# Moving the layer-norm application from ScalarE to VectorE with per-half signalling, and reordering VectorE's prologue

A Trainium2 kernel in raw Bass, reviewed for correctness before it was run.

## The reference

~~~python
import numpy as np
import jax
import jax.numpy as jnp
def _softmax(x, axis=-1):
    return jax.nn.softmax(x, axis=axis)
def _gelu(x):
    return jax.nn.gelu(x, approximate=True)
def _silu(x):
    return jax.nn.silu(x)
def _sigmoid(x):
    return jax.nn.sigmoid(x)
def _layernorm(x, axis=-1, eps=1e-05):
    m = jnp.mean(x, axis=axis, keepdims=True)
    v = jnp.var(x, axis=axis, keepdims=True)
    return (x - m) / jnp.sqrt(v + eps)
def _scatter_add(tgt, idx, src, axis=0):
    return tgt.at[idx].add(src)
def _segment_sum(src, seg, n):
    return jax.ops.segment_sum(src, seg, n)
kernel_name = 'mk_flamingo_gated_d1_seqx_r8_09de60'
def setup_inputs(seed: int=0):
    np.random.seed(seed)
    _w = jnp.asarray
    def _rec_inputs():
        import jax
        import jax.numpy as jnp
        _rk = jax.random.key(seed)
        x = -0.000125 + 0.9999 * jax.random.normal(jax.random.fold_in(_rk, 1), (8, 256, 256), jnp.float32)
        _lenS = 256 - jax.random.randint(jax.random.fold_in(_rk, 7), (8,), 0, max(1, 256 // 4) + 1, jnp.int32)
        _lenS2 = 64 - jax.random.randint(jax.random.fold_in(_rk, 8), (8,), 0, max(1, 64 // 4) + 1, jnp.int32)
        _ctx_2048P = jax.random.normal(jax.random.fold_in(_rk, 11), (8, 16, 256), jnp.float32)
        _ctx_2048c = jax.random.dirichlet(jax.random.fold_in(_rk, 511), 0.3 * jnp.ones((16,), jnp.float32), (8, 64))
        _ctx_2048t = jnp.einsum('bsk,bkd->bsd', _ctx_2048c, _ctx_2048P)
        _ctx_2048t = _ctx_2048t * jax.lax.rsqrt(jnp.mean(jnp.square(_ctx_2048t)) + 1e-12) * 0.953939
        ctx_2048 = 0.00222621 + 0.99962 * (_ctx_2048t + 0.3 * jax.random.normal(jax.random.fold_in(_rk, 611), (8, 64, 256), jnp.float32))
        itok_Sx4_0_63 = jax.random.randint(jax.random.fold_in(_rk, 12), (256, 4), 0, 64, jnp.int32)
        _g = jax.random.normal(jax.random.fold_in(_rk, 9001), (2, 1), jnp.float32)
        _g = jnp.sign(_g) * jnp.maximum(jnp.abs(_g), 1.0) + (_g == 0) * 1.0
        g_xattn = _g[0]
        g_ffn = _g[1]
        return (x, ctx_2048, itok_Sx4_0_63, g_xattn, g_ffn)
    x, ctx_2048, itok_Sx4_0_63, g_xattn, g_ffn = _rec_inputs()
    def _L0_xattn_setup():
        import math
        import jax, jax.numpy as jnp
        import numpy as np
        B, S, D, N, K, TOPK = (4, 512, 256, 64, 4, 2)
        key = jax.random.key(seed)
        k0, k1, k2, k3, k4 = jax.random.split(key, 5)
        token_states = jax.random.normal(k0, (B, S, D), dtype=jnp.float32)
        set_states = jax.random.normal(k1, (B, N, D), dtype=jnp.float32)
        desc_router = jax.random.normal(k2, (N, D), dtype=jnp.float32)
        token_to_sets = jax.random.randint(k3, (S, K), 0, N)
        bound = 1.0 / math.sqrt(D)
        W_q = jax.random.uniform(k4, (D, D), jnp.float32, -bound, bound)
        b_q = jnp.zeros((D,), jnp.float32)
        return {'token_states': token_states, 'set_states': set_states, 'desc_router': desc_router, 'W_q': W_q, 'b_q': b_q, 'token_to_sets': token_to_sets}
    _L0_xattn_all = _L0_xattn_setup()
    _L0_xattn_in = {k: v for k, v in _L0_xattn_all.items() if k in ('desc_router', 'W_q', 'b_q')}
    del _L0_xattn_all
    def _L0_ffn_setup():
        import jax, jax.numpy as jnp
        import numpy as np
        BLOCK_SIZE = 32
        HIDDEN_SIZE = 256
        MLP_DIM = 2048
        NVFP4_LUT = jnp.array([0.0, 0.5, 1.0, 1.5, 2.0, 3.0, 4.0, 6.0, 0.0, -0.5, -1.0, -1.5, -2.0, -3.0, -4.0, -6.0], dtype=jnp.float32)
        def dequant_nvfp4(W_packed, scales, block=BLOCK_SIZE):
            N = W_packed.shape[0]
            low = W_packed & 15
            high = W_packed >> 4 & 15
            idx = jnp.stack([low, high], axis=-1).reshape(N, -1)
            vals = NVFP4_LUT[idx]
            K = vals.shape[1]
            vals = vals.reshape(N, K // block, block) * scales[:, :, None]
            return vals.reshape(N, K)
        key = jax.random.key(seed)
        ks = jax.random.split(key, 7)
        x = jax.random.normal(ks[0], (4, 32, HIDDEN_SIZE), dtype=jnp.float32)
        gate_W_packed = jax.random.randint(ks[1], (MLP_DIM, HIDDEN_SIZE // 2), 0, 32, dtype=jnp.int32)
        gate_scales = jax.random.uniform(ks[2], (MLP_DIM, HIDDEN_SIZE // BLOCK_SIZE), dtype=jnp.float32) * 0.1 + 0.001
        up_W_packed = jax.random.randint(ks[3], (MLP_DIM, HIDDEN_SIZE // 2), 0, 32, dtype=jnp.int32)
        up_scales = jax.random.uniform(ks[4], (MLP_DIM, HIDDEN_SIZE // BLOCK_SIZE), dtype=jnp.float32) * 0.1 + 0.001
        down_W_packed = jax.random.randint(ks[5], (HIDDEN_SIZE, MLP_DIM // 2), 0, 32, dtype=jnp.int32)
        down_scales = jax.random.uniform(ks[6], (HIDDEN_SIZE, MLP_DIM // BLOCK_SIZE), dtype=jnp.float32) * 0.1 + 0.001
        return {'x': x, 'gate_W_packed': gate_W_packed, 'gate_scales': gate_scales, 'up_W_packed': up_W_packed, 'up_scales': up_scales, 'down_W_packed': down_W_packed, 'down_scales': down_scales}
    _L0_ffn_all = _L0_ffn_setup()
    _L0_ffn_in = {k: v for k, v in _L0_ffn_all.items() if k in ('gate_W_packed', 'gate_scales', 'up_W_packed', 'up_scales', 'down_W_packed', 'down_scales')}
    del _L0_ffn_all
    return {'x': x, 'ctx_2048': ctx_2048, 'itok_Sx4_0_63': itok_Sx4_0_63, 'g_xattn': g_xattn, 'g_ffn': g_ffn, 'L0_xattn_desc_router': _L0_xattn_in['desc_router'], 'L0_xattn_W_q': _L0_xattn_in['W_q'], 'L0_xattn_b_q': _L0_xattn_in['b_q'], 'L0_ffn_gate_W_packed': _L0_ffn_in['gate_W_packed'], 'L0_ffn_gate_scales': _L0_ffn_in['gate_scales'], 'L0_ffn_up_W_packed': _L0_ffn_in['up_W_packed'], 'L0_ffn_up_scales': _L0_ffn_in['up_scales'], 'L0_ffn_down_W_packed': _L0_ffn_in['down_W_packed'], 'L0_ffn_down_scales': _L0_ffn_in['down_scales']}
def reference(x, ctx_2048, itok_Sx4_0_63, g_xattn, g_ffn, L0_xattn_desc_router, L0_xattn_W_q, L0_xattn_b_q, L0_ffn_gate_W_packed, L0_ffn_gate_scales, L0_ffn_up_W_packed, L0_ffn_up_scales, L0_ffn_down_W_packed, L0_ffn_down_scales):
    import jax
    import jax.numpy as jnp
    def _L0_xattn_ref(token_states, set_states, desc_router, W_q, b_q, token_to_sets):
        import math
        import jax, jax.numpy as jnp
        import numpy as np
        B, S, D, N, K, TOPK = (4, 512, 256, 64, 4, 2)
        batch, seq_len, d = token_states.shape
        num_sets = set_states.shape[1]
        scale = 1.0 / math.sqrt(d)
        q = jnp.einsum('bsd,ed->bse', token_states, W_q) + b_q
        scores = jnp.einsum('bse,ne->bsn', q, desc_router) * scale
        valid = token_to_sets >= 0
        mask = ((token_to_sets[:, :, None] == jnp.arange(num_sets)[None, None, :]) & valid[:, :, None]).any(axis=1)
        neg_inf = jnp.array(-jnp.inf, scores.dtype)
        scores = jnp.where(mask[None, :, :], scores, neg_inf)
        topk_vals, topk_idx = jax.lax.top_k(scores, TOPK)
        b_i = jnp.arange(batch)[:, None, None]
        s_i = jnp.arange(seq_len)[None, :, None]
        scores = jnp.full_like(scores, neg_inf).at[b_i, s_i, topk_idx].set(topk_vals)
        weights = jax.nn.softmax(scores, axis=-1)
        return jnp.einsum('bsn,bnd->bsd', weights, set_states)
    def _L0_ffn_ref(x, gate_W_packed, gate_scales, up_W_packed, up_scales, down_W_packed, down_scales):
        import jax, jax.numpy as jnp
        import numpy as np
        BLOCK_SIZE = 32
        HIDDEN_SIZE = 256
        MLP_DIM = 2048
        NVFP4_LUT = jnp.array([0.0, 0.5, 1.0, 1.5, 2.0, 3.0, 4.0, 6.0, 0.0, -0.5, -1.0, -1.5, -2.0, -3.0, -4.0, -6.0], dtype=jnp.float32)
        def dequant_nvfp4(W_packed, scales, block=BLOCK_SIZE):
            N = W_packed.shape[0]
            low = W_packed & 15
            high = W_packed >> 4 & 15
            idx = jnp.stack([low, high], axis=-1).reshape(N, -1)
            vals = NVFP4_LUT[idx]
            K = vals.shape[1]
            vals = vals.reshape(N, K // block, block) * scales[:, :, None]
            return vals.reshape(N, K)
        B, S, H = x.shape
        xt = x.reshape(B * S, H)
        Wg = dequant_nvfp4(gate_W_packed, gate_scales)
        Wu = dequant_nvfp4(up_W_packed, up_scales)
        Wd = dequant_nvfp4(down_W_packed, down_scales)
        gate = jnp.einsum('th,nh->tn', xt, Wg)
        up = jnp.einsum('th,nh->tn', xt, Wu)
        gelu = jnp.tanh(0.7978845608028654 * (gate + 0.044715 * gate ** 3)) * gate * 0.5 + gate * 0.5
        inter = gelu * up
        out = jnp.einsum('tn,hn->th', inter, Wd)
        return out.reshape(B, S, H)
    x = x + jnp.tanh(g_xattn[0]) * _L0_xattn_ref(_layernorm(x, axis=-1), ctx_2048, L0_xattn_desc_router, L0_xattn_W_q, L0_xattn_b_q, itok_Sx4_0_63)
    x = x + jnp.tanh(g_ffn[0]) * _L0_ffn_ref(_layernorm(x, axis=-1), L0_ffn_gate_W_packed, L0_ffn_gate_scales, L0_ffn_up_W_packed, L0_ffn_up_scales, L0_ffn_down_W_packed, L0_ffn_down_scales)
    return x
_drawn_inputs = setup_inputs
def setup_inputs(seed=0):
    import zlib
    import numpy as np
    out = dict(_drawn_inputs(seed))
    spreads = {'L0_xattn_b_q': (0.0, 0.1)}
    factors = {}
    for name, (base, spread) in spreads.items():
        noise = np.random.default_rng([zlib.crc32(name.encode()), seed]).standard_normal(out[name].shape)
        drawn = base * np.exp(spread * noise) if base else spread * noise
        out[name] = jnp.asarray(drawn.astype(out[name].dtype))
    for name, factor in factors.items():
        out[name] = (out[name] * factor).astype(out[name].dtype)
    return out
~~~

## The kernel before

This version passed the check below.

Parts that the change does not touch are left out, as marked.

~~~python
from contextlib import ExitStack
import concourse.bass as bass
from concourse import mybir
ALU = mybir.AluOpType
ACT = mybir.ActivationFunctionType
F32 = mybir.dt.float32
F32R = mybir.dt.float32r
F16 = mybir.dt.float16
I32 = mybir.dt.int32
U32 = mybir.dt.uint32
U8 = mybir.dt.uint8
F8E5 = mybir.dt.float8e5
P = 128
LN_EPS = 1e-5
MASKED = -3.0e38
GELU_CUBIC = 0.044715
GELU_SCALE = 0.7978845608028654
LOW_NIBBLES = 0x0F0F0F0F
CODE_BITS = 0x8E8E8E8E - (1 << 32)
FP4_SHIFT = 16384.0
def build_program(
    nc: bass.Bass,
# ... lines 23 to 37 left out
):
    BATCH, SEQ, D = x.shape
    SETS = ctx_sets.shape[1]
    PICKS = token_sets.shape[1]
    MLP = gate_packed.shape[0]
    KT = D // P
    TILES = BATCH * SEQ // P
    CT = 4
    CHUNKS = TILES // CT
    TOK = CT * P
    HALVES = SEQ // P
    CB = CT // HALVES
    ST = HALVES * P
    UNITS = MLP // P
    CODES = 3 * D // 2
    WU = 3 * D
    BLK = 32
    SU = WU // BLK
    PG = 2
    PRING = 4
    RING = 2
    SCORE_SCALE = float(D) ** -0.5
    assert KT == 2 and HALVES == 2 and UNITS % RING == 0 and down_packed.shape[0] == D
    LEAD = 2
    DECODE_LEAD = 3
    COMPACT_LEAD = 4
    LAG = 2
    (STATS_1, CENTER_1, TURN_1, SCORE, WEIGH, SPREAD, TURN_PROBS, ATTEND, STATS_2, CENTER_2,
     TURN_2) = range(11)
    SEQ_BEGIN = (0, 4)
    AT_OUT = (12, 15)
# ... lines 69 to 71 left out
    with ExitStack() as stack:
        def sb(name, shape, dt=F32):
            return stack.enter_context(nc.sbuf_tensor(name, shape, dt))
        def psum(name, shape):
            return stack.enter_context(nc.psum_tensor(name, shape, F32))
        def sem(name):
            return stack.enter_context(nc.semaphore(name))
        x_sb = sb("x_sb", [P, TILES, D])
        ctx_sb = sb("ctx_sb", [SETS, BATCH, D])
        tok_sb = sb("tok_sb", [P, HALVES, PICKS], I32)
        router_sb = sb("router_sb", [SETS, D])
        bq_sb = sb("bq_sb", [P, KT])
        router_t = sb("router_t", [P, KT, SETS])
        score_w = sb("score_w", [P, KT, SETS])
        iota_i = sb("iota_i", [P, SETS], I32)
        iota_f = sb("iota_f", [P, SETS])
        allowed = sb("allowed", [P, HALVES, SETS])
        score_bias = sb("score_bias", [P, HALVES, SETS])
        gates_in = sb("gates_in", [P, 2])
        gates = sb("gates", [P, 2])
        half_gate = sb("half_gate", [P, 2])
        ident = sb("ident", [P, P])
        minus_half = sb("minus_half", [P, HALVES])
        stats = sb("stats", [P, CB, HALVES, 6])
        mean_var = sb("mean_var", [P, CB, HALVES, 2])
        var_eps = sb("var_eps", [P, CB, HALVES])
        rstd = sb("rstd", [P, CB, HALVES])
        shift = sb("shift", [P, CB, HALVES])
        normed = sb("normed", [P, CB, HALVES, D])
        ln1_t = sb("ln1_t", [P, CB, KT, ST])
        scores = sb("scores", [P, CB, HALVES, SETS])
        top8 = sb("top8", [P, CB, HALVES, 8])
        top8_at = sb("top8_at", [P, CB, HALVES, 8], U32)
        top2_at = sb("top2_at", [P, CB, HALVES, 2])
        lead = sb("lead", [P, CB, HALVES])
        lead_tanh = sb("lead_tanh", [P, CB, HALVES])
        w_first = sb("w_first", [P, CB, HALVES])
        w_second = sb("w_second", [P, CB, HALVES])
        probs_a = sb("probs_a", [P, HALVES, SETS])
        probs_b = sb("probs_b", [P, HALVES, SETS])
        probs = sb("probs", [P, CB, HALVES, SETS])
        probs_t = sb("probs_t", [SETS, CB, ST])
        out_t = sb("out_t", [P, KT, TOK])
# ... lines 115 to 152 left out
        router_turned = sem("router_turned")
        router_copied = sem("router_copied")
        score_w_done = sem("score_w_done")
        score_w_copied = sem("score_w_copied")
        gates_ready = sem("gates_ready")
        compacted = sem("compacted")
        lined_up = sem("lined_up")
        unpacked = sem("unpacked")
        scaled = sem("scaled")
        unit_turned = sem("unit_turned")
        hi_stored = sem("hi_stored")
        lo_stored = sem("lo_stored")
        attn = sem("attn")
        var_ready = sem("var_ready")
        rstd_ready = sem("rstd_ready")
        shift_ready = sem("shift_ready")
        normed_ready = sem("normed_ready")
        ln1_turned = sem("ln1_turned")
        ln1_copied = sem("ln1_copied")
        scores_done = sem("scores_done")
        scores_read = sem("scores_read")
        lead_ready = sem("lead_ready")
        lead_tanh_ready = sem("lead_tanh_ready")
        probs_ready = sem("probs_ready")
        probs_turned = sem("probs_turned")
        probs_copied = sem("probs_copied")
        attended = sem("attended")
        x_updated = sem("x_updated")
        ln2_turned = sem("ln2_turned")
        xt_hi_ready = sem("xt_hi_ready")
        xt_lo_ready = sem("xt_lo_ready")
# ... lines 184 to 197 left out
        def turned_unit(u):
            return (gate_ps, up_ps, misc_ps)[min(u, LEAD)]
        def next_sequences(c, n, stage):
            return [(c + 1) * CB + i for i in range(CB) if c + 1 < CHUNKS and n == SEQ_BEGIN[i] + stage]
        LN_COUNT = {(0, 0): 1, (1, 0): 2, (0, 1): 3, (1, 1): 4}
        for c in range(CHUNKS):
            for n in range(UNITS):
                for ln, stage in ((0, STATS_1), (1, STATS_2)):
                    for b in next_sequences(c, n, stage):
                        LN_COUNT[b, ln] = len(LN_COUNT) + 1
        block = stack.enter_context(nc.Block())
        @block.sync
        def _(sp):
            def load_x(b0, b1, done):
                t = slice(b0 * HALVES, b1 * HALVES)
                sp.dma_start(x_sb[:, t, :], x_v[:, t, :]).then_inc(done, 16)
            def load_packed(g):
                at = g * PG % PRING
                ring = slice(at, at + PG)
                units = slice(g * PG * P, (g + 1) * PG * P)
                if g * PG >= PRING:
                    sp.wait_ge(compacted, (g + 1) * PG - PRING)
                for m, src in ((0, gate_packed), (1, up_packed)):
                    sp.dma_start(packed[:, ring, m * P:(m + 1) * P],
                                 src[units, :].rearrange("(u p) j -> p u j", p=P)).then_inc(packed_loaded[g], 16)
                half = P // 2
                for a in range(KT):
# ... lines 225 to 227 left out
            def load_scales(u0, u1, done):
                rows = slice(u0 * P, u1 * P)
                for m, src in ((0, gate_scales), (1, up_scales)):
                    sp.dma_start(scales_sb[:, u0:u1, m * D // BLK:(m + 1) * D // BLK],
                                 src[rows, :].rearrange("(u p) b -> p u b", p=P)).then_inc(done, 16)
                q = P // BLK
                for a in range(KT):
# ... lines 235 to 254 left out
            for b in range(2 * CHUNKS):
                sp.wait_ge(out_ready, b + 1)
                t = slice(b * HALVES, (b + 1) * HALVES)
                sp.dma_start(out_v[:, t, :], x_sb[:, t, :]).then_inc(stored, 16)
            sp.wait_ge(stored, 16 * 2 * CHUNKS)
        @block.gpsimd
        def _(pool):
            pool.dma_start(tok_sb[:, :, :], token_sets.rearrange("(h p) k -> p h k", p=P)).then_inc(tokens_loaded, 16)
            pool.memset(ident[:, :], 0.0).then_inc(ident_made, 1)
            pool.iota(iota_i[:, :], [[1, SETS]], base=0, channel_multiplier=0).then_inc(iota_made, 1)
            pool.wait_ge(ident_made, 1)
            pool.affine_select(out=ident[:, :], in_=ident[:, :], compare_op=ALU.not_equal, fill=1.0, base=0,
                               pattern=[[-1, P]], channel_multiplier=1).then_inc(ident_made, 1)
            pool.memset(minus_half[:, :], -0.5).then_inc(minus_half_made, 1)
            pool.wait_ge(mask_made, 1)
            pool.tensor_tensor(hits[:, 0:2], hits[:, 0:2], hits[:, 2:4], ALU.add).then_inc(mask_made, 1)
            def scale_unit(u):
                if u == 0:
                    pool.wait_ge(scales_loaded, 16 * 4)
                if u == PRING:
                    pool.wait_ge(scales_rest_loaded, 16 * 4)
                pool.wait_ge(unpacked, u + 1)
                if u >= 2:
                    pool.wait_ge(unit_turned, u - 1)
                q = P // BLK
                codes = code_bits[:, u % 2, :].bitcast(F8E5).rearrange("p (g i b k) -> p g i b k", i=2, b=q, k=BLK // 2)
                w = w_nat[:, u % 2, :].rearrange("p (g i b k) -> p g i b k", i=2, b=q, k=BLK // 2)
                s = (scales_sb[:, u, :].rearrange("p (g b) -> p g b", b=q).unsqueeze(3)
                     .to_broadcast([P, WU // P, q, BLK // 2]))
                for i in range(2):
                    pool.tensor_tensor(w[:, :, i], codes[:, :, i], s, ALU.mult).then_inc(scaled, 1)
            def root(b, ln):
                pool.wait_ge(var_ready, LN_COUNT[b, ln])
                if (b, ln) == (0, 0):
                    pool.wait_ge(minus_half_made, 1)
                if b >= CB or ln > 0:
                    pool.wait_ge(normed_ready, LN_COUNT[(b, 0) if ln else (b - CB, 1)])
                pool.tensor_tensor(rstd[:, b % CB, :], var_eps[:, b % CB, :], minus_half[:, :],
                                   ALU.pow).then_inc(rstd_ready, 1)
            def low_part(s):
                pool.wait_ge(inter_hi, s + 1)
                if s >= 2:
                    pool.wait_ge(down_done, s - 1)
                pool.tensor_tensor(act_lo[:, s % 2, :], act[:, s % RING, :],
                                   act_hi[:, s % RING, :].bitcast(F32), ALU.subtract).then_inc(inter_lo, 1)
            root(0, 0)
            pool.wait_ge(mask_made, 2)
            pool.tensor_tensor(allowed[:, :, :], hits[:, 0], hits[:, 1], ALU.add).then_inc(mask_made, 1)
            root(1, 0)
            scale_unit(0)
            scale_unit(1)
            root(0, 1)
            root(1, 1)
            scale_unit(2)
            for c in range(CHUNKS):
                for n in range(UNITS):
                    if c * UNITS + n >= 1:
                        low_part(c * UNITS + n - 1)
                    if c == 0 and n + DECODE_LEAD < UNITS:
                        scale_unit(n + DECODE_LEAD)
                    for b in next_sequences(c, n, STATS_1):
                        root(b, 0)
                    for b in next_sequences(c, n, STATS_2):
                        root(b, 1)
            low_part(CHUNKS * UNITS - 1)
        @block.scalar
        def _(sc):
# ... lines 322 to 324 left out
            sc.activation(router_t[:, :, :], acc_ps[:, 0, 0:KT * SETS].rearrange("p (k n) -> p k n", k=KT),
                          ACT.Copy).then_inc(router_copied, 1)
            def compact(u):
                if u % PG == 0:
                    sc.wait_ge(packed_loaded[u // PG], 16 * 4)
                if u >= 2:
                    sc.wait_ge(unpacked, u - 1)
                sc.activation(code_bytes[:, u % 2, :].bitcast(U8),
                              packed[:, u % PRING, :].bitcast(U8).rearrange("p (j b) -> p j b", b=4)[:, :, 0],
                              ACT.Copy).then_inc(compacted, 1)
            def unit_high(u):
                sc.wait_ge(unit_turned, u + 1)
                for b in range(2):
                    sc.activation(w_hi[:, u, b * WU // 2:(b + 1) * WU // 2], turned_unit(u)[:, b, 0:WU // 2],
                                  ACT.Copy, scale=FP4_SHIFT).then_inc(hi_stored, 1)
            def normalise(b, ln):
                sc.wait_ge(shift_ready, LN_COUNT[b, ln])
                if b >= CB or ln > 0:
                    if ln > 0:
                        sc.wait_ge(ln1_turned, b + 1)
                    else:
                        sc.wait_ge(ln2_turned, b - CB + 1)
                for h in range(HALVES):
                    into, src = normed[:, b % CB, h, :], x_sb[:, b * HALVES + h, :]
                    if ln > 0:
                        into = into.rearrange("p (k i j) -> p k i j", k=KT, i=2)
                        src = src.rearrange("p (k j i) -> p k i j", k=KT, i=2)
                    i = sc.activation(into, src, ACT.Identity,
                                      bias=shift[:, b % CB, h:h + 1], scale=rstd[:, b % CB, h:h + 1])
                i.then_inc(normed_ready, 1)
            def half(b):
                return misc_ps[:, b % CB, :].rearrange("p (k t) -> p k t", k=KT)
            def ln1_out(b):
                sc.wait_ge(ln1_turned, b + 1)
                sc.activation(ln1_t[:, b % CB, :, :], half(b), ACT.Copy).then_inc(ln1_copied, 1)
            def lead_out(b):
                sc.wait_ge(lead_ready, b + 1)
                sc.activation(lead_tanh[:, b % CB, :], lead[:, b % CB, :], ACT.Tanh, scale=0.5).then_inc(lead_tanh_ready, 1)
            def probs_out(b):
                sc.wait_ge(probs_turned, b + 1)
                sc.activation(probs_t[:, b % CB, :], misc_ps[0:SETS, b % CB, 0:ST], ACT.Copy).then_inc(probs_copied, 1)
            def ln2_high(b):
                sc.wait_ge(ln2_turned, b + 1)
                at = b % CB * ST
                sc.activation(xt_hi[:, b // CB, :, at:at + ST], half(b), ACT.Copy).then_inc(xt_hi_ready, 1)
            def acc_out(c):
# ... lines 371 to 373 left out
                for a in range(KT):
                    sc.activation(out_t[:, a, :], acc_ps[:, a, :], ACT.Copy, scale=gates[:, 1:2]).then_inc(acc_copied, 1)
            def square(s):
                sc.wait_ge(gate_done, s + 1)
                if s >= RING:
                    sc.wait_ge(inter_lo, s - RING + 1)
                sc.activation(act[:, s % RING, :], gate_ps[:, s % 2, :], ACT.Square).then_inc(squared, 1)
                if s >= 2:
                    sc.wait_ge(inter_done, s - 1)
                sc.activation(half_gu[:, s % 2, :], gate_ps[:, s % 2, :], ACT.Copy, scale=0.5).then_inc(halved, 1)
            def tanh(s):
                sc.wait_ge(cubic_done, s + 1)
                sc.activation(act[:, s % RING, :], act[:, s % RING, :], ACT.Tanh,
                              scale=2.0 * GELU_SCALE * GELU_CUBIC).then_inc(tanh_done, 1)
            def high_part(s):
                sc.wait_ge(inter_done, s + 1)
                if s >= RING:
                    sc.wait_ge(down_done, s - RING + 1)
                sc.activation(act_hi[:, s % RING, :], act[:, s % RING, :], ACT.Copy).then_inc(inter_hi, 1)
            normalise(0, 0)
            normalise(1, 0)
            sc.wait_ge(small_loaded, 16 * 3)
            sc.activation(gates[:, :], gates_in[:, :], ACT.Tanh).then_inc(gates_ready, 1)
            sc.wait_ge(score_w_done, 1)
            sc.activation(score_w[:, :, :], acc_ps[:, 1, 0:KT * SETS].rearrange("p (k n) -> p k n", k=KT),
                          ACT.Copy).then_inc(score_w_copied, 1)
            ln1_out(0)
            compact(0)
            ln1_out(1)
            compact(1)
            for b in range(CB):
                lead_out(b)
            unit_high(0)
            for b in range(CB):
                probs_out(b)
            compact(2)
            unit_high(1)
            for b in range(CB):
                normalise(b, 1)
            for b in range(CB):
                ln2_high(b)
            compact(3)
            for c in range(CHUNKS):
                for n in range(UNITS):
                    s = c * UNITS + n
                    if c == 0 and LEAD <= n + 1 < UNITS:
                        unit_high(n + 1)
                    square(s)
                    for b in next_sequences(c, n, WEIGH):
                        lead_out(b)
                    if s >= 1:
                        high_part(s - 1)
                    for b in next_sequences(c, n, CENTER_1):
                        normalise(b, 0)
                    for b in next_sequences(c, n, CENTER_2):
                        normalise(b, 1)
                    for b in next_sequences(c, n, TURN_1):
                        ln1_out(b)
                    for b in next_sequences(c, n, TURN_PROBS):
                        probs_out(b)
                    for b in next_sequences(c, n, TURN_2):
                        ln2_high(b)
                    tanh(s)
                    if c > 0 and n == LAG - 1:
                        acc_out(c - 1)
                    if c == 0 and n + COMPACT_LEAD < UNITS:
                        compact(n + COMPACT_LEAD)
            high_part(CHUNKS * UNITS - 1)
            acc_out(CHUNKS - 1)
        @block.vector
        def _(dve):
# ... lines 445 to 448 left out
            def after(done):
                dve.wait_ge(attn, reached[done])
            def tile_stats(b, ln):
                if ln > 0:
                    dve.wait_ge(x_updated, b + 1)
                elif b < CB:
                    dve.wait_ge(x_loaded[b], 16)
                elif b == CB:
                    dve.wait_ge(x_rest_loaded, 16)
                for h in range(HALVES):
                    i = dve.bn_stats(stats[:, b % CB, h, :], x_sb[:, b * HALVES + h, :])
                mark(("stats", b, ln), i)
            def aggregate(b, ln):
                after(("stats", b, ln))
                for h in range(HALVES):
                    i = dve.bn_aggr(mean_var[:, b % CB, h, :], stats[:, b % CB, h, :])
                mark(("mean_var", b, ln), i)
            def add_eps(b, ln):
                after(("mean_var", b, ln))
                dve.tensor_scalar(var_eps[:, b % CB, :], mean_var[:, b % CB, :, 1], LN_EPS, None,
                                  ALU.add).then_inc(var_ready, 1)
            def center(b, ln):
                q = b % CB
                dve.wait_ge(rstd_ready, LN_COUNT[b, ln])
                dve.scalar_tensor_tensor(shift[:, q, :], mean_var[:, q, :, 0], -1.0, rstd[:, q, :],
                                         ALU.mult, ALU.mult).then_inc(shift_ready, 1)
            def read_scores(b):
                q = b % CB
                dve.wait_ge(scores_done, b + 1)
                dve.scalar_tensor_tensor(
                    scores[:, q, :, :].rearrange("p h n -> p (h n)"), misc_ps[:, q, 0:HALVES * SETS], SCORE_SCALE,
                    score_bias[:, :, :].rearrange("p h n -> p (h n)"), ALU.mult, ALU.add).then_inc(scores_read, 1)
            def find_top(b):
                dve.wait_ge(scores_read, b + 1)
                for h in range(HALVES):
                    i = dve.max(top8[:, b % CB, h, :], scores[:, b % CB, h, :])
                mark(("top8", b), i)
            def find_lead(b):
                q = b % CB
                after(("top8", b))
                dve.tensor_tensor(lead[:, q, :], top8[:, q, :, 0], top8[:, q, :, 1], ALU.subtract).then_inc(lead_ready, 1)
            def find_where(b):
                q = b % CB
# ... lines 492 to 495 left out
            def top_two(b):
                q = b % CB
                after(("top8_at", b))
                dve.tensor_copy(top2_at[:, q, :, :], top8_at[:, q, :, 0:2])
            def weigh(b):
                q = b % CB
                dve.wait_ge(lead_tanh_ready, b + 1)
                dve.tensor_scalar(w_first[:, q, :], lead_tanh[:, q, :], 1.0, half_gate[:, 0:1], ALU.add, ALU.mult)
                mark(("weights", b), dve.tensor_scalar(w_second[:, q, :], lead_tanh[:, q, :], half_gate[:, 1:2],
                                                       half_gate[:, 0:1], ALU.mult, ALU.add))
            def spread(b):
                q = b % CB
                after(("weights", b))
                for h in range(HALVES):
                    dve.tensor_scalar(probs_a[:, h, :], iota_f[:, :], top2_at[:, q, h, 0:1], w_first[:, q, h:h + 1],
                                      ALU.is_equal, ALU.mult)
                    i = dve.tensor_scalar(probs_b[:, h, :], iota_f[:, :], top2_at[:, q, h, 1:2],
                                          w_second[:, q, h:h + 1], ALU.is_equal, ALU.mult)
                mark(("spread", b), i)
            def join(b):
                after(("spread", b))
                dve.tensor_tensor(probs[:, b % CB, :, :], probs_a[:, :, :], probs_b[:, :, :],
                                  ALU.add).then_inc(probs_ready, 1)
            def tiles(b):
                return x_sb[:, b * HALVES:(b + 1) * HALVES, :].rearrange("p t d -> p (t d)")
            def add_attention(b):
                dve.wait_ge(attended, b + 1)
                dve.tensor_tensor(tiles(b), misc_ps[:, b % CB, :], tiles(b), ALU.add).then_inc(x_updated, 1)
            def ln2_low(b):
                dve.wait_ge(xt_hi_ready, b + 1)
                at = b % CB * ST
                dve.tensor_tensor(xt_lo[:, b // CB, :, at:at + ST],
                                  misc_ps[:, b % CB, :].rearrange("p (k t) -> p k t", k=KT),
                                  xt_hi[:, b // CB, :, at:at + ST].bitcast(F32), ALU.subtract).then_inc(xt_lo_ready, 1)
            def add_output(b):
                dve.wait_ge(out_turned, b + 1)
                dve.tensor_tensor(tiles(b), misc_ps[:, b % CB, :], tiles(b), ALU.add).then_inc(out_ready, 1)
            def unpack(u, stage):
                both = nibbles[:, :, :, :].rearrange("p g i j -> p (g i j)")
                words = code_bytes[:, u % 2, :].rearrange("p (g j) -> p g j", g=WU // P)
                if stage == 0:
                    dve.wait_ge(compacted, u + 1)
                    if u > 0:
                        dve.wait_ge(unpacked, u)
                    dve.tensor_scalar(nibbles[:, :, 0, :], words, LOW_NIBBLES, None, ALU.bitwise_and)
                    dve.tensor_scalar(nibbles[:, :, 1, :], words, 4, LOW_NIBBLES,
                                      ALU.logical_shift_right, ALU.bitwise_and).then_inc(lined_up, 1)
                elif stage == 1:
                    dve.wait_ge(lined_up, 2 * u + 1)
                    dve.scalar_tensor_tensor(both, both, 3, both, ALU.logical_shift_left,
                                             ALU.bitwise_or).then_inc(lined_up, 1)
                else:
                    dve.wait_ge(lined_up, 2 * u + 2)
                    if u >= 2:
# ... lines 550 to 552 left out
            def unit_low(u):
                dve.wait_ge(hi_stored, 2 * (u + 1))
                for b in range(2):
                    part = slice(b * WU // 2, (b + 1) * WU // 2)
                    dve.scalar_tensor_tensor(w_lo[:, u, part], turned_unit(u)[:, b, 0:WU // 2], FP4_SHIFT,
                                             w_hi[:, u, part].bitcast(F32), ALU.mult,
                                             ALU.subtract).then_inc(lo_stored, 1)
            def cubic(s):
                dve.wait_ge(halved, s + 1)
                a = act[:, s % RING, :]
                dve.scalar_tensor_tensor(a, a, 1.0 / GELU_CUBIC, half_gu[:, s % 2, :], ALU.add,
                                         ALU.mult).then_inc(cubic_done, 1)
            def gate_up(s):
                dve.wait_ge(up_done, s + 1)
                dve.wait_ge(cubic_done, s + 1)
                h = half_gu[:, s % 2, :]
                dve.tensor_tensor(h, up_ps[:, s % 2, :], h, ALU.mult).then_inc(gated_up, 1)
            def combine(s):
                dve.wait_ge(tanh_done, s + 1)
                dve.wait_ge(gated_up, s + 1)
                a = act[:, s % RING, :]
                dve.scalar_tensor_tensor(a, a, 1.0, half_gu[:, s % 2, :], ALU.add, ALU.mult).then_inc(inter_done, 1)
            tile_stats(0, 0)
            dve.wait_ge(iota_made, 1)
# ... lines 577 to 591 left out
            dve.wait_ge(mask_made, 3)
            dve.tensor_scalar(allowed[:, :, :], allowed[:, :, :], 0.5, MASKED, ALU.is_lt, ALU.mult).then_inc(mask_made, 1)
            dve.wait_ge(mask_made, 4)
            dve.wait_ge(score_w_copied, 1)
            cb = acc_ps[:, 1, KT * SETS:(KT + 1) * SETS].unsqueeze(1).to_broadcast([P, HALVES, SETS])
            mark("score_bias", dve.scalar_tensor_tensor(score_bias[:, :, :], cb, SCORE_SCALE, allowed[:, :, :],
                                                        ALU.mult, ALU.add))
            for stage in range(3):
                unpack(0, stage)
            after("score_bias")
            dve.wait_ge(gates_ready, 1)
            for i, sign in enumerate((0.5, -0.5)):
                dve.tensor_scalar(half_gate[:, i:i + 1], gates[:, 0:1], sign, None, ALU.mult)
            read_scores(0)
            find_top(0)
            unpack(1, 0)
            find_lead(0)
            find_where(0)
            read_scores(1)
            top_two(0)
            find_top(1)
            weigh(0)
            find_lead(1)
            find_where(1)
            spread(0)
            top_two(1)
            join(0)
            unpack(1, 1)
            weigh(1)
            unpack(1, 2)
            spread(1)
            join(1)
            unit_low(0)
            add_attention(0)
            unpack(2, 0)
            tile_stats(0, 1)
            unpack(2, 1)
            aggregate(0, 1)
            add_attention(1)
            add_eps(0, 1)
            tile_stats(1, 1)
            center(0, 1)
            aggregate(1, 1)
            unpack(2, 2)
            add_eps(1, 1)
            unit_low(1)
            center(1, 1)
            ln2_low(0)
            ln2_low(1)
            for c in range(CHUNKS):
                for n in range(UNITS):
                    s = c * UNITS + n
                    ahead = n + DECODE_LEAD if c == 0 and n + DECODE_LEAD < UNITS else None
                    def attention(*parts):
                        for stage, part, *ln in parts:
                            for b in next_sequences(c, n, stage):
                                part(b, *ln)
                    if c == 0 and LEAD <= n + 1 < UNITS:
                        unit_low(n + 1)
                    attention((CENTER_1, center, 0), (CENTER_2, center, 1), (STATS_1, tile_stats, 0),
                              (STATS_2, tile_stats, 1), (WEIGH, find_where), (SPREAD, spread))
                    if ahead:
                        unpack(ahead, 0)
                    cubic(s)
                    attention((STATS_1, aggregate, 0), (STATS_2, aggregate, 1), (WEIGH, top_two), (SPREAD, join))
                    if ahead:
                        unpack(ahead, 1)
                    gate_up(s)
                    attention((STATS_1, add_eps, 0), (STATS_2, add_eps, 1), (WEIGH, weigh), (SCORE, read_scores),
                              (ATTEND, add_attention), (TURN_2, ln2_low))
                    if ahead:
                        unpack(ahead, 2)
                    attention((SCORE, find_top),)
                    combine(s)
# ... lines 666 to 671 left out
        def _(pe):
# ... lines 673 to 677 left out
                                     ident[0:SETS, 0:SETS])
                i.then_inc(router_turned, 1)
            def fold_router():
                pe.wait_ge(router_copied, 1)
                pe.wait_ge(wq_loaded, 16)
                for k in range(KT):
                    for e in range(KT):
                        pe.matmul(acc_ps[:, 1, k * SETS:(k + 1) * SETS], wq_sb[:, e, k * P:(k + 1) * P],
                                  router_t[:, e, :], start=(e == 0), stop=(e == KT - 1))
                pe.wait_ge(bq_spread, 1)
                for e in range(KT):
                    i = pe.matmul(acc_ps[:, 1, KT * SETS:(KT + 1) * SETS], bq_wide[:, e, :], router_t[:, e, :],
                                  start=(e == 0), stop=(e == KT - 1))
                i.then_inc(score_w_done, 1)
            def turn_normed(b, ln, done):
                pe.wait_ge(normed_ready, LN_COUNT[b, ln])
                for k in range(KT):
                    for h in range(HALVES):
                        at = k * ST + h * P
                        i = pe.transpose(misc_ps[:, b % CB, at:at + P], normed[:, b % CB, h, k * P:(k + 1) * P], ident[:, :])
                i.then_inc(done, 1)
            def score(b):
                pe.wait_ge(ln1_copied, b + 1)
                if b == 0:
                    pe.wait_ge(score_w_copied, 1)
                for h in range(HALVES):
                    for k in range(KT):
                        i = pe.matmul(misc_ps[:, b % CB, h * SETS:(h + 1) * SETS], ln1_t[:, b % CB, k, h * P:(h + 1) * P],
                                      score_w[:, k, :], start=(k == 0), stop=(k == KT - 1))
                i.then_inc(scores_done, 1)
            def turn_probs(b):
                pe.wait_ge(probs_ready, b + 1)
                for h in range(HALVES):
# ... lines 711 to 722 left out
            def turn_unit(u):
                pe.wait_ge(scaled, 2 * (u + 1))
                for i6 in range(WU // P):
                    b, at = divmod(i6 * P, WU // 2)
                    into = turned_unit(u)[:, b, at:at + P]
                    if i6 < 2 * KT:
                        into = into.rearrange("p (i j) -> p j i", i=2)
                    i = pe.transpose(into, w_nat[:, u % 2, i6 * P:(i6 + 1) * P], ident[:, :])
                i.then_inc(unit_turned, 1)
            def unit_copied(u):
                pe.wait_ge(hi_stored, 2 * (u + 1))
                pe.wait_ge(lo_stored, 2 * (u + 1))
            def project(c, n, m, into, done):
                first, last = True, (KT - 1, 2)
                for k in range(KT):
                    w = slice(m * D + k * P, m * D + (k + 1) * P)
                    for j, (wt, xt) in enumerate(((w_hi, xt_hi), (w_hi, xt_lo), (w_lo, xt_hi))):
                        i = pe.matmul(into, wt[:, n, w], xt[:, c, k, :], start=first, stop=(k, j) == last)
                        first = False
                i.then_inc(done, 1)
            def down(s):
# ... lines 744 to 747 left out
                for part in range(3):
                    if part == 2:
                        pe.wait_ge(inter_lo, s + 1)
                    for a in range(KT):
                        wt = w_lo if part == 1 else w_hi
                        h = act_lo[:, s % 2, :] if part == 2 else act_hi[:, s % RING, :]
                        i = pe.matmul(acc_ps[:, a, :], wt[:, n, 2 * D + a * P:2 * D + (a + 1) * P], h,
                                      start=(n == 0 and part == 0), stop=(n == UNITS - 1 and part == 2))
# ... lines 756 to 768 left out
            for b in range(CB):
                turn_normed(b, 0, ln1_turned)
            for b in range(CB):
                score(b)
# ... lines 773 to 778 left out
            for b in range(CB):
                turn_normed(b, 1, ln2_turned)
            for c in range(CHUNKS):
                pe.wait_ge(xt_lo_ready, CB * (c + 1))
                for n in range(UNITS):
# ... lines 784 to 794 left out
                    left = None
                    for stage, run, done in (
                        (TURN_1, lambda b: turn_normed(b, 0, ln1_turned), ln1_copied),
                        (SCORE, score, scores_read),
                        (TURN_PROBS, turn_probs, probs_copied),
                        (ATTEND, attend, x_updated),
                        (TURN_2, lambda b: turn_normed(b, 1, ln2_turned), xt_lo_ready),
                    ):
                        for b in next_sequences(c, n, stage):
                            if c == 0:
                                unit_copied(min(n + LEAD - 1, UNITS - 1))
# ... lines 806 to 825 left out
_INS = ["x", "ctx_2048", "itok_Sx4_0_63", "g_xattn", "g_ffn", "L0_xattn_desc_router", "L0_xattn_W_q", "L0_xattn_b_q",
        "L0_ffn_gate_W_packed", "L0_ffn_gate_scales", "L0_ffn_up_W_packed", "L0_ffn_up_scales",
        "L0_ffn_down_W_packed", "L0_ffn_down_scales"]
_OUTS = [((8, 256, 256), "float32")]
def kernel(**inputs):
# ... lines 831 to 836 left out
    for name in _INS:
        a = _np.ascontiguousarray(inputs[name])
        arrays[f"in_{name}_dram"] = a
        args.append(nc.dram_tensor(f"in_{name}_dram", a.shape, _mybir.dt.from_np(a.dtype), kind="ExternalInput").ap())
    for i, (shape, dtype) in enumerate(_OUTS):
        dt = _mybir.dt.from_np(_np.dtype(dtype))
        args.append(nc.dram_tensor(f"out_{i}_dram", shape, dt, kind="ExternalOutput").ap())
# ... lines 844 to 848 left out
~~~

## The change

The normalisation `(x - mean) * rstd` is now applied by one VectorE `tensor_scalar` per half. This replaces a VectorE pass that built `shift` followed by a ScalarE activation, so it removes a buffer, a semaphore and a cross-engine hop. `normed_ready` now counts halves, which lets TensorE start transposing the first half while the second is still being normalised. In the prologue, the routing steps of the first two sequences are interleaved more tightly, and the decode of weight unit 1 moves behind them so that the attention chain finishes sooner.

~~~diff
--- before.py
+++ after.py
@@ -95,9 +95,8 @@
         stats = sb("stats", [P, CB, HALVES, 6])
         mean_var = sb("mean_var", [P, CB, HALVES, 2])
         var_eps = sb("var_eps", [P, CB, HALVES])
         rstd = sb("rstd", [P, CB, HALVES])
-        shift = sb("shift", [P, CB, HALVES])
         normed = sb("normed", [P, CB, HALVES, D])
         ln1_t = sb("ln1_t", [P, CB, KT, ST])
         scores = sb("scores", [P, CB, HALVES, SETS])
         top8 = sb("top8", [P, CB, HALVES, 8])
@@ -164,9 +163,8 @@
         lo_stored = sem("lo_stored")
         attn = sem("attn")
         var_ready = sem("var_ready")
         rstd_ready = sem("rstd_ready")
-        shift_ready = sem("shift_ready")
         normed_ready = sem("normed_ready")
         ln1_turned = sem("ln1_turned")
         ln1_copied = sem("ln1_copied")
         scores_done = sem("scores_done")
@@ -287,9 +285,9 @@
                 pool.wait_ge(var_ready, LN_COUNT[b, ln])
                 if (b, ln) == (0, 0):
                     pool.wait_ge(minus_half_made, 1)
                 if b >= CB or ln > 0:
-                    pool.wait_ge(normed_ready, LN_COUNT[(b, 0) if ln else (b - CB, 1)])
+                    pool.wait_ge(normed_ready, HALVES * LN_COUNT[(b, 0) if ln else (b - CB, 1)])
                 pool.tensor_tensor(rstd[:, b % CB, :], var_eps[:, b % CB, :], minus_half[:, :],
                                    ALU.pow).then_inc(rstd_ready, 1)
             def low_part(s):
                 pool.wait_ge(inter_hi, s + 1)
@@ -336,23 +334,8 @@
                 sc.wait_ge(unit_turned, u + 1)
                 for b in range(2):
                     sc.activation(w_hi[:, u, b * WU // 2:(b + 1) * WU // 2], turned_unit(u)[:, b, 0:WU // 2],
                                   ACT.Copy, scale=FP4_SHIFT).then_inc(hi_stored, 1)
-            def normalise(b, ln):
-                sc.wait_ge(shift_ready, LN_COUNT[b, ln])
-                if b >= CB or ln > 0:
-                    if ln > 0:
-                        sc.wait_ge(ln1_turned, b + 1)
-                    else:
-                        sc.wait_ge(ln2_turned, b - CB + 1)
-                for h in range(HALVES):
-                    into, src = normed[:, b % CB, h, :], x_sb[:, b * HALVES + h, :]
-                    if ln > 0:
-                        into = into.rearrange("p (k i j) -> p k i j", k=KT, i=2)
-                        src = src.rearrange("p (k j i) -> p k i j", k=KT, i=2)
-                    i = sc.activation(into, src, ACT.Identity,
-                                      bias=shift[:, b % CB, h:h + 1], scale=rstd[:, b % CB, h:h + 1])
-                i.then_inc(normed_ready, 1)
             def half(b):
                 return misc_ps[:, b % CB, :].rearrange("p (k t) -> p k t", k=KT)
             def ln1_out(b):
                 sc.wait_ge(ln1_turned, b + 1)
@@ -389,10 +372,8 @@
                 sc.wait_ge(inter_done, s + 1)
                 if s >= RING:
                     sc.wait_ge(down_done, s - RING + 1)
                 sc.activation(act_hi[:, s % RING, :], act[:, s % RING, :], ACT.Copy).then_inc(inter_hi, 1)
-            normalise(0, 0)
-            normalise(1, 0)
             sc.wait_ge(small_loaded, 16 * 3)
             sc.activation(gates[:, :], gates_in[:, :], ACT.Tanh).then_inc(gates_ready, 1)
             sc.wait_ge(score_w_done, 1)
             sc.activation(score_w[:, :, :], acc_ps[:, 1, 0:KT * SETS].rearrange("p (k n) -> p k n", k=KT),
@@ -408,10 +389,8 @@
                 probs_out(b)
             compact(2)
             unit_high(1)
             for b in range(CB):
-                normalise(b, 1)
-            for b in range(CB):
                 ln2_high(b)
             compact(3)
             for c in range(CHUNKS):
                 for n in range(UNITS):
@@ -422,12 +401,8 @@
                     for b in next_sequences(c, n, WEIGH):
                         lead_out(b)
                     if s >= 1:
                         high_part(s - 1)
-                    for b in next_sequences(c, n, CENTER_1):
-                        normalise(b, 0)
-                    for b in next_sequences(c, n, CENTER_2):
-                        normalise(b, 1)
                     for b in next_sequences(c, n, TURN_1):
                         ln1_out(b)
                     for b in next_sequences(c, n, TURN_PROBS):
                         probs_out(b)
@@ -469,10 +444,19 @@
                                   ALU.add).then_inc(var_ready, 1)
             def center(b, ln):
                 q = b % CB
                 dve.wait_ge(rstd_ready, LN_COUNT[b, ln])
-                dve.scalar_tensor_tensor(shift[:, q, :], mean_var[:, q, :, 0], -1.0, rstd[:, q, :],
-                                         ALU.mult, ALU.mult).then_inc(shift_ready, 1)
+                if ln > 0:
+                    dve.wait_ge(ln1_turned, b + 1)
+                elif b >= CB:
+                    dve.wait_ge(ln2_turned, b - CB + 1)
+                for h in range(HALVES):
+                    into, src = normed[:, q, h, :], x_sb[:, b * HALVES + h, :]
+                    if ln > 0:
+                        into = into.rearrange("p (k i j) -> p k i j", k=KT, i=2)
+                        src = src.rearrange("p (k j i) -> p k i j", k=KT, i=2)
+                    dve.tensor_scalar(into, src, mean_var[:, q, h, 0:1], rstd[:, q, h:h + 1], ALU.subtract,
+                                      ALU.mult).then_inc(normed_ready, 1)
             def read_scores(b):
                 q = b % CB
                 dve.wait_ge(scores_done, b + 1)
                 dve.scalar_tensor_tensor(
@@ -603,25 +587,24 @@
             for i, sign in enumerate((0.5, -0.5)):
                 dve.tensor_scalar(half_gate[:, i:i + 1], gates[:, 0:1], sign, None, ALU.mult)
             read_scores(0)
             find_top(0)
-            unpack(1, 0)
             find_lead(0)
             find_where(0)
             read_scores(1)
             top_two(0)
             find_top(1)
             weigh(0)
             find_lead(1)
+            spread(0)
             find_where(1)
-            spread(0)
+            join(0)
+            weigh(1)
             top_two(1)
-            join(0)
-            unpack(1, 1)
-            weigh(1)
-            unpack(1, 2)
             spread(1)
             join(1)
+            for stage in range(3):
+                unpack(1, stage)
             unit_low(0)
             add_attention(0)
             unpack(2, 0)
             tile_stats(0, 1)
@@ -689,11 +672,11 @@
                     i = pe.matmul(acc_ps[:, 1, KT * SETS:(KT + 1) * SETS], bq_wide[:, e, :], router_t[:, e, :],
                                   start=(e == 0), stop=(e == KT - 1))
                 i.then_inc(score_w_done, 1)
             def turn_normed(b, ln, done):
-                pe.wait_ge(normed_ready, LN_COUNT[b, ln])
-                for k in range(KT):
-                    for h in range(HALVES):
+                for h in range(HALVES):
+                    pe.wait_ge(normed_ready, HALVES * (LN_COUNT[b, ln] - 1) + h + 1)
+                    for k in range(KT):
                         at = k * ST + h * P
                         i = pe.transpose(misc_ps[:, b % CB, at:at + P], normed[:, b % CB, h, k * P:(k + 1) * P], ident[:, :])
                 i.then_inc(done, 1)
             def score(b):
~~~

## The check

The check is the build for the chip, then a run in the instruction-level simulator with its race detector on. The run must end, and the outputs must be finite and agree with the reference within bounds. The ways it can end:

A. it passes
B. a data race: two accesses to the same memory (SBUF, PSUM or DRAM) that nothing orders, a PSUM bank conflict among them
C. a semaphore race: a wait that different increments can meet, or an increment or clear that is not ordered with a wait and can change what the wait sees
D. deadlock or hang: instructions wait on each other for ever, whether the build finds the cycle, the simulator stops, or the run times out
E. NaN or inf turns up in an output or on the way
F. wrong values: finite, but they differ from the reference by more than the check allows
G. a read of memory that was never written or still holds another tile's data, or an access out of bounds
H. the build refuses the kernel: no space, an operand or instruction that the hardware rules do not allow, or a check of the builder such as low-precision accumulation
I. the chip stops the program with an error

## The review, before the run

**Least trusted: `top2_at` in the reordered prologue.**
- The writer is `top_two(b)`: `dve.tensor_copy(top2_at[:, q, :, :], top8_at[:, q, :, 0:2])`. It carries no increment.
- The reader is `spread(b)`, which takes `top2_at[:, q, h, 0:1]` as a pointer scalar. Its only wait is `after(("weights", b))`.
- This is sound only if `top_two(b)` is issued before `weigh(b)`. VectorE completes in order, so the `weights` mark then implies that the copy has landed.

The orders, one by one:
- Sequence 0: `top_two(0)`, `find_top(1)`, `weigh(0)`, `find_lead(1)`, `spread(0)`. The copy precedes the mark, so it is safe.
- Sequence 1, before: `top_two(1)`, `join(0)`, `unpack(1, 1)`, `weigh(1)`, `unpack(1, 2)`, `spread(1)`. Safe.
- Sequence 1, after: `join(0)`, `weigh(1)`, `top_two(1)`, `spread(1)`. The `weights` mark now comes before the copy.
- Steady loop: `(WEIGH, top_two)` runs in the block before `(WEIGH, weigh)`. Safe.

The visible marks put attn in the order top8(0), top8_at(0), top8(1), weights(0), spread(0), top8_at(1), weights(1). `top_two(1)` waits for top8_at(1), and `spread(1)` waits for weights(1). That count can be reached while the copy is still in flight, and no semaphore reports the copy at all.

The next instruction therefore reads `top2_at[:, 1, 0, 0:1]` with nothing ordering it after its write. The Trainium skill's VectorE page says program order and the DRAIN do not protect this, and that a fresh [P,1] operand is read stale. The kernel itself guards such same-engine pairs, for example `find_top` on `scores_read` and `combine` on `gated_up`.

**`normed_ready` counts: safe.** Each `center` adds 2. `turn_normed` waits for `HALVES * (LN_COUNT[b, ln] - 1) + h + 1`, so (0,0) waits 1 then 2 and (1,1) waits 7 then 8. `root` waits for both halves of the previous user. Centers run in `LN_COUNT` order: n = 1, 5, 9, 13 follows stats at 0, 4, 8, 12.

**`normed` reuse: safe.** `center` waits for `ln1_turned` at b+1, or `ln2_turned` at b-CB+1, before overwriting.

**`rstd` and `mean_var`: safe.** `rstd_ready` covers `rstd`, and transitively `mean_var` through `add_eps` and `var_ready`. `root` rewrites `rstd` only after both halves have read it. A later `aggregate` waits on a stats mark issued after the `center`.

**`misc_ps` before a transpose: safe in the visible code.** `normed_ready` no longer comes from ScalarE, so its earlier PSUM reads need another path. `ln2_low` waits on `xt_hi_ready` and precedes the next `center` on VectorE, which supplies it. `add_attention` also precedes `center(b, 1)`.

**`probs_a`/`probs_b` reuse: safe.** `join(0)` precedes the weights(1) mark that `spread(1)` waits for.

**Deadlock: none found.** `unpack(1, ·)` now follows `join(1)`. The routing chain needs `lead_out`, which follows `compact(1)`, and that has no `unpacked` wait. `scale_unit(1)` precedes `root(0, 1)` on GpSimd, but `unpack(1, 2)` precedes `center(0, 1)` on VectorE. The `lined_up` counts are unchanged.

**Shapes and numerics: safe.** Both pointer scalars are fp32 [P,1]. The ln > 0 rearrangements are those ScalarE used. `(x - mean) * rstd` matches the reference.

A simulator that completes each VectorE instruction before the next might still give right values, but the race detector should report the pair first. If the read came before the write, it would meet unwritten bytes of `top2_at[:, 1]`.

Chances: A 7%, B 84%, C 2%, D 2%, E 1%, F 1%, G 2%, H 1%, I 0%.

Forecast: B.

## The result

The version failed with a data race.

~~~text
RaceCondition: Single-core race (core 0)
READ(top2_at) without proper synchronization with prior op WRITE(top2_at) which is DVE instruction #48, but this READ is only synchronized with DVE instructions through #47.
Prior Instruction I-1329 : DVE TensorCopy wait:S[attn]>=11 out=[dt.float32@top2_at_set+4:[[8, 128], [1, 4]]] in=[dt.uint32@top8_at_set+16:[[32, 128], [8, 2], [1, 2]]] 
Current Instruction I-1331 : DVE TensorScalarPtr wait:S[attn]>=12 out=[dt.float32@probs_a_set:[[128, 128], [1, 64]]] in=[dt.float32@iota_f_set:[[64, 128], [1, 64]], dt.float32@top2_at_set+4:[[8, 128], [1, 1]], dt.float32@w_first_set+2:[[4, 128], [1, 1]]] op0=AluOpType.is_equal reverse0=False op1=AluOpType.mult reverse1=False apply_transpose=False is_tensor_scalar_addr=False is_scalar_tensor_tensor=False is_tensor_tensor_scan=False negate_second_output=False 
~~~

## The repair

A later version passed the same check. Against the failing version:

~~~diff
--- before.py
+++ after.py
@@ -592,20 +592,20 @@
             find_where(0)
             read_scores(1)
             top_two(0)
             find_top(1)
             weigh(0)
             find_lead(1)
             spread(0)
             find_where(1)
             join(0)
+            top_two(1)
             weigh(1)
-            top_two(1)
             spread(1)
             join(1)
             for stage in range(3):
                 unpack(1, stage)
             unit_low(0)
             add_attention(0)
             unpack(2, 0)
             tile_stats(0, 1)
             unpack(2, 1)
~~~

## Why

**The fault.** `top_two(b)` writes `top2_at` with a bare `dve.tensor_copy(top2_at[:, q, :, :], top8_at[:, q, :, 0:2])`, which increments no semaphore. Its reader is `spread(b)`, which takes `top2_at[:, q, h, 0:1]` as a pointer scalar and waits only on `after(("weights", b))`.

The copy is therefore ordered before the read only indirectly. It must be issued ahead of `weigh(b)`, whose last instruction carries the `weights` mark. VectorE's queue is in order, so reaching that mark then implies that the copy is done too.

The change broke this in the prologue for sequence 1. Before, the order was `top_two(1)`, `join(0)`, `unpack(1, 1)`, `weigh(1)`, `unpack(1, 2)`, `spread(1)`. After, it is `join(0)`, `weigh(1)`, `top_two(1)`, `spread(1)`. The mark now precedes the copy.

**How the message comes about.**
- One partition of `top2_at` holds CB · HALVES · 2 = 8 elements, so sequence 1 starts at element 4. The write `top2_at_set+4` of four elements is `top_two(1)`. Its `wait:S[attn]>=11` is the `top8_at` mark of sequence 1.
- The read is a `TensorScalarPtr` into `probs_a_set` with operands `top2_at_set+4` and `w_first_set+2`. That is the first instruction of `spread(1)`, at h = 0. Its `wait:S[attn]>=12` is the `weights` mark of sequence 1.
- The copy is `DVE instruction #48`, and the read is `only synchronized with DVE instructions through #47`. In code order the instruction just ahead of the copy is the `w_second` operation of `weigh(1)`, which carries the mark. So value 12 covers #47 and stops one short of the write.

Sequence 0 keeps `top_two(0)` ahead of `weigh(0)`. The steady loop also runs `(WEIGH, top_two)` before `(WEIGH, weigh)`. The prologue's sequence 1 is the only visible place with the order inverted.

**The repair.** It moves `top_two(1)` one line up, in front of `weigh(1)`, and changes nothing else. The mark that `spread(1)` waits for is now on an instruction issued after the copy, so the existing wait covers it.

This is a cure and not a silencing. The read now waits for a real increment from a later instruction of an in-order engine, and the two operations of `weigh(1)` stand between the copy and the read.

Every other part of the change is kept in the version that passed. That covers the removal of `shift`, `shift_ready` and `normalise`, the new `center`, `normed_ready` counted in halves, the per-half wait in `turn_normed`, and `unpack(1, …)` moved behind `join(1)`. None of them causes a failure of this check.

**Not settled.** The run stopped at the detector, so it does not show which values the simulator would have used or whether the outputs would have agreed. Giving the copy its own mark and having `spread` wait for it as well as for `weights` should also work, with `top_two` on either side of `weigh` as long as both are issued before `spread` (not run).

## On a chip

Possibly: the Trainium skill's page "VectorE: DVE Perf Modes" reports that, with no semaphore between two consecutive DVE operations, a fresh [P,1] result used as the next operation's per-partition scalar was read stale in every trial. That measurement had `tensor_reduce` as the producer, not `tensor_copy`, and no wait between the two, while the read here still waits for the instruction just ahead of the copy, which may delay it, so harm here (a wrong first index for half 0 of sequence 1) is an inference and was not run on a chip.

## The review in hindsight

The review named the pair and the letter. The deciding step was to notice that `top_two(b)` "carries no increment" and that the `weights` wait protects it only when the copy is issued first. It then wrote out the order for sequence 0, for sequence 1 before and after, and for the steady loop.

Its list of attn marks ends with top8_at(1), weights(1). This agrees with the waits of 11 and 12 in the message, and the element it predicted, `top2_at[:, 1, 0, 0:1]`, is the `top2_at_set+4` reported. Its verdicts that the `normed_ready` counts, the buffer reuse and the moved `unpack` calls were safe are borne out by the later version, which keeps all of them and passes.

## What to carry to other kernels

When calls on one engine are reordered, list the instructions that increment nothing, and for each find the later increment that its reader actually waits for. That increment can cover such a write only while the write is issued before the instruction that carries it. Moving it one line past the mark leaves a same-engine read-after-write open, which program order alone does not close. Check every copy of the sequence separately, since here the prologue's second sequence broke while the first and the steady loop stayed sound.
